# Reordering of tensor-engine slots, conversion-chunk points and LayerNorm points, with two output-projection tiles moved to other PSUM banks

A Trainium2 kernel in raw Bass, reviewed for correctness before it was run.

## The reference

~~~python
import numpy as np
import jax
import jax.numpy as jnp
def _softmax(x, axis=-1):
    return jax.nn.softmax(x, axis=axis)
def _gelu(x):
    return jax.nn.gelu(x, approximate=True)
def _silu(x):
    return jax.nn.silu(x)
def _sigmoid(x):
    return jax.nn.sigmoid(x)
def _layernorm(x, axis=-1, eps=1e-05):
    m = jnp.mean(x, axis=axis, keepdims=True)
    v = jnp.var(x, axis=axis, keepdims=True)
    return (x - m) / jnp.sqrt(v + eps)
def _scatter_add(tgt, idx, src, axis=0):
    return tgt.at[idx].add(src)
def _segment_sum(src, seg, n):
    return jax.ops.segment_sum(src, seg, n)
kernel_name = 'mk_flamingo_gated_d1_seqx_r4_00dab9'
def setup_inputs(seed: int=0):
    np.random.seed(seed)
    _w = jnp.asarray
    def _rec_inputs():
        import jax
        import jax.numpy as jnp
        _rk = jax.random.key(seed)
        x = 7.22e-05 + 1 * jax.random.normal(jax.random.fold_in(_rk, 1), (4, 512, 512), jnp.float32)
        _lenS = 512 - jax.random.randint(jax.random.fold_in(_rk, 7), (4,), 0, max(1, 512 // 4) + 1, jnp.int32)
        _lenS2 = 512 - jax.random.randint(jax.random.fold_in(_rk, 8), (4,), 0, max(1, 512 // 4) + 1, jnp.int32)
        _ctx_512P = jax.random.normal(jax.random.fold_in(_rk, 11), (4, 16, 128), jnp.float32)
        _ctx_512c = jax.random.dirichlet(jax.random.fold_in(_rk, 511), 0.3 * jnp.ones((16,), jnp.float32), (4, 512))
        _ctx_512t = jnp.einsum('bsk,bkd->bsd', _ctx_512c, _ctx_512P)
        _ctx_512t = _ctx_512t * jax.lax.rsqrt(jnp.mean(jnp.square(_ctx_512t)) + 1e-12) * 0.953939
        ctx_512 = -0.000514642 + 1.00011 * (_ctx_512t + 0.3 * jax.random.normal(jax.random.fold_in(_rk, 611), (4, 512, 128), jnp.float32))
        _g = jax.random.normal(jax.random.fold_in(_rk, 9001), (2, 1), jnp.float32)
        _g = jnp.sign(_g) * jnp.maximum(jnp.abs(_g), 1.0) + (_g == 0) * 1.0
        g_xattn = _g[0]
        g_ffn = _g[1]
        return (x, ctx_512, g_xattn, g_ffn)
    x, ctx_512, g_xattn, g_ffn = _rec_inputs()
    def _L0_xattn_setup():
        import jax, jax.numpy as jnp
        import numpy as np
        B, S, H, NH, L = (2, 512, 512, 16, 128)
        HD = H // NH
        key = jax.random.key(seed)
        k1, k2, k3, k4, k5 = jax.random.split(key, 5)
        scale = 0.02
        return {'q': jax.random.normal(k1, (B, S, H), dtype=jnp.float32), 'latent_kv': jax.random.normal(k2, (B, S, L), dtype=jnp.float32), 'Wq': jax.random.normal(k3, (H, H), dtype=jnp.float32) * scale, 'Wkv_expand': jax.random.normal(k4, (2 * H, L), dtype=jnp.float32) * scale, 'Wout': jax.random.normal(k5, (H, H), dtype=jnp.float32) * scale}
    _L0_xattn_all = _L0_xattn_setup()
    _L0_xattn_in = {k: v for k, v in _L0_xattn_all.items() if k in ('Wq', 'Wkv_expand', 'Wout')}
    del _L0_xattn_all
    def _L0_ffn_setup():
        import jax, jax.numpy as jnp
        import numpy as np
        BF16 = jnp.bfloat16
        E4M3 = jnp.float8_e4m3fn
        FEATURES = 512
        HIDDEN = 2048
        B, S = (4, 512)
        def _qdot(x, w, out_dtype=BF16):
            return jnp.dot(x.astype(E4M3), w.astype(E4M3), preferred_element_type=out_dtype)
        key = jax.random.key(seed)
        k1, k2, k3 = jax.random.split(key, 3)
        x = jax.random.normal(k1, (B, S, FEATURES), dtype=BF16)
        w_gating = jax.random.normal(k2, (2, FEATURES, HIDDEN), dtype=jnp.float32) / np.sqrt(FEATURES)
        w_linear = jax.random.normal(k3, (HIDDEN, FEATURES), dtype=jnp.float32) / np.sqrt(HIDDEN)
        return {'x': x, 'w_gating': w_gating, 'w_linear': w_linear}
    _L0_ffn_all = _L0_ffn_setup()
    _L0_ffn_in = {k: v for k, v in _L0_ffn_all.items() if k in ('w_gating', 'w_linear')}
    del _L0_ffn_all
    return {'x': x, 'ctx_512': ctx_512, 'g_xattn': g_xattn, 'g_ffn': g_ffn, 'L0_xattn_Wq': _L0_xattn_in['Wq'], 'L0_xattn_Wkv_expand': _L0_xattn_in['Wkv_expand'], 'L0_xattn_Wout': _L0_xattn_in['Wout'], 'L0_ffn_w_gating': _L0_ffn_in['w_gating'], 'L0_ffn_w_linear': _L0_ffn_in['w_linear']}
def reference(x, ctx_512, g_xattn, g_ffn, L0_xattn_Wq, L0_xattn_Wkv_expand, L0_xattn_Wout, L0_ffn_w_gating, L0_ffn_w_linear):
    import jax
    import jax.numpy as jnp
    def _L0_xattn_ref(q, latent_kv, Wq, Wkv_expand, Wout):
        import jax, jax.numpy as jnp
        import numpy as np
        B, S, H, NH, L = (2, 512, 512, 16, 128)
        HD = H // NH
        b, sq, _ = q.shape
        sk = latent_kv.shape[1]
        qp = q @ Wq.T
        kv = latent_kv @ Wkv_expand.T
        k, v = jnp.split(kv, 2, axis=-1)
        qh = qp.reshape(b, sq, NH, HD).transpose(0, 2, 1, 3)
        kh = k.reshape(b, sk, NH, HD).transpose(0, 2, 1, 3)
        vh = v.reshape(b, sk, NH, HD).transpose(0, 2, 1, 3)
        inv_sqrt_d = 1.0 / jnp.sqrt(jnp.float32(HD))
        scores = jnp.einsum('bhqd,bhkd->bhqk', qh, kh) * inv_sqrt_d
        causal = jnp.tril(jnp.ones((sq, sk), dtype=bool))
        scores = jnp.where(causal, scores, jnp.finfo(scores.dtype).min)
        attn = jax.nn.softmax(scores, axis=-1)
        out = jnp.einsum('bhqk,bhkd->bhqd', attn, vh)
        out = out.transpose(0, 2, 1, 3).reshape(b, sq, H)
        return out @ Wout.T
    def _L0_ffn_ref(x, w_gating, w_linear):
        import jax, jax.numpy as jnp
        import numpy as np
        BF16 = jnp.bfloat16
        E4M3 = jnp.float8_e4m3fn
        FEATURES = 512
        HIDDEN = 2048
        B, S = (4, 512)
        def _qdot(x, w, out_dtype=BF16):
            return jnp.dot(x.astype(E4M3), w.astype(E4M3), preferred_element_type=out_dtype)
        ff_gate = _qdot(x, w_gating[0])
        gate_value = jax.nn.gelu(ff_gate)
        ff1 = _qdot(x, w_gating[1])
        activations = gate_value * ff1
        outputs = _qdot(activations, w_linear)
        return outputs
    x = x + jnp.tanh(g_xattn[0]) * _L0_xattn_ref(_layernorm(x, axis=-1), ctx_512, L0_xattn_Wq, L0_xattn_Wkv_expand, L0_xattn_Wout)
    x = x + jnp.tanh(g_ffn[0]) * _L0_ffn_ref(_layernorm(x, axis=-1), L0_ffn_w_gating, L0_ffn_w_linear)
    return x
_drawn_inputs = setup_inputs
def setup_inputs(seed=0):
    import zlib
    import numpy as np
    out = dict(_drawn_inputs(seed))
    spreads = {}
    factors = {'L0_xattn_Wq': 13.393}
    for name, (base, spread) in spreads.items():
        noise = np.random.default_rng([zlib.crc32(name.encode()), seed]).standard_normal(out[name].shape)
        drawn = base * np.exp(spread * noise) if base else spread * noise
        out[name] = jnp.asarray(drawn.astype(out[name].dtype))
    for name, factor in factors.items():
        out[name] = (out[name] * factor).astype(out[name].dtype)
    return out
~~~

## The kernel before

This version passed the check below.

Parts that the change does not touch are left out, as marked.

~~~python
from contextlib import ExitStack
from itertools import count
import concourse.bass as bass
from concourse import mybir
F32 = mybir.dt.float32
F32R = mybir.dt.float32r
F16 = mybir.dt.float16
BF16 = mybir.dt.bfloat16
FP8 = mybir.dt.float8e4
U16 = mybir.dt.uint16
ALU = mybir.AluOpType
ACT = mybir.ActivationFunctionType
AX = mybir.AxisListType
P = 128
HEADS_IN_GROUP = 4
HD = P // HEADS_IN_GROUP
PARTS = 3 * HD
STACK = PARTS + 2
W_SCALE = -(2.0**-20)
A_SCALE = 2.0**-8
EPS = 1e-5
MASKED = -1.0e30
LEAST_MAGIC = 1.5 * 2.0**-6
BITS_MAGIC = 1.5 * 2.0**30
SLOT = "K Q S00 S01 M0 S10 M1 S11 V0 M2 M3 S20 M4 S21 M5 V1 M6 S30 M7 S31 M8 V2 M9 M10 M11 V3 T".split()
SLOT_1 = "K Q S00 S01 H0 H1 S10 M0 S11 M1 V0 M2 M3 S20 M4 S21 M5 V1 M6 S30 M7 S31 M8 V2 M9 M10 M11 V3 T".split()
SLOT_2 = "H2 H3 K S00 S01 Q S10 M0 S11 M1 V0 M2 M3 S20 M4 S21 M5 V1 M6 S30 M7 S31 M8 V2 M9 M10 M11 V3 T".split()
SLOT_3 = SLOT + ["W0", "W1"]
def flamingo_layer(nc, x, ctxT, g_xattn, g_ffn, wqT, wkvT, woT, w_gating, w_linear, out):
    B, S, D = x.shape
    L = ctxT.shape[1]
    F = w_linear.shape[0]
    TT = S // P
    KD = D // P
    GROUPS = D // P
    FT = F // P
    SCALE = float(HD) ** -0.5
    assert L == P and S == 512 and D == 512 and TT == 4 and GROUPS == 4
    MAX_UNITS = [(q, h, 2) for q in (0, 1) for h in (0, 2)] + [(q, h, 1) for q in (2, 3) for h in range(4)]
    NM = len(MAX_UNITS)
    FULL_RATE = 256
# ... lines 42 to 47 left out
    NC = len(chunks)
    FFN = GROUPS + 1
    places = [(0, u) for u in (-2, -1, 1, 3, 5, 7, 9, 11)]
    places += [(g + 1, u) for g in range(GROUPS) for u in (-2, -1, 2, 4, 6, 7, 9)]
    LATE = len(places)
    places += [(FFN, j) for j in range(12)]
    chunk_after_unit = {place: c for c, place in enumerate(places)}
    assert len(chunk_after_unit) == NC
    RING, LATE_RING = 8, 3
    def chunk_before(c):
        return (c - LATE_RING if c - LATE_RING >= LATE else -1) if c >= LATE else c - RING
    def ring_place(c):
        return RING + c % LATE_RING if c >= LATE else c % RING
# ... lines 61 to 66 left out
    with ExitStack() as stack:
        def sb(name, shape, dt):
            return stack.enter_context(nc.sbuf_tensor(name, shape, dt))
        def sem(name):
            return stack.enter_context(nc.semaphore(name))
# ... lines 72 to 98 left out
        gelu, y_bf = ([half[:, 256 * i:256 * i + 256].bitcast(BF16) for i in range(2)] for half in q_part)
        w_raw = [x_res[:, i, :] for i in range(TT)]
        w_raw += [w_down[:, 8 + 2 * i:10 + 2 * i, :].rearrange("p j f -> p (j f)").bitcast(F32) for i in range(4)]
        w_magic = [big[:, 3584 + 256 * i:3584 + 256 * i + 256].bitcast(BF16) for i in range(2)]
        w_magic.append(sb("w_magic", [P, 512], BF16)[:, :])
        MAGICS = len(w_magic)
        w_raw += [x_tile[0][:, :], x_tile[1][:, :], ctx_raw[:, :]]
        w_magic_late = [k_part[i // 2][:, 256 * (i % 2):256 * (i % 2) + 256].bitcast(BF16) for i in range(MAGICS)]
        def magic_of_chunk(c):
            return (w_magic_late if c >= LATE else w_magic)[c % MAGICS]
        ident = sb("ident", [P, P], F32)
        ident_bf = sb("ident_bf", [P, P], BF16)
        mask_bf = sb("mask_bf", [P, P], BF16)
        ones = sb("ones", [P, HD], F32)
        gate_raw = sb("gate_raw", [P, 2], F32)
        gate = sb("gate", [P, 2], F32)
        stats = sb("stats", [P, 2, 6], F32)
        moments = sb("moments", [P, 2, 2], F32)
        rstd = sb("rstd", [P, 2], F32)
        table_loader = sb("table_loader", [P, 2], F32)
        minus_half = sb("minus_half", [P, 1], F32)
        psum = [stack.enter_context(nc.psum_tensor(f"scoresT{i}", [P, 2, 512], F32)) for i in range(2)]
        work = [stack.enter_context(nc.psum_tensor(f"work{i}", [P, 512], F32)) for i in range(2)]
        ps_att = stack.enter_context(nc.psum_tensor("ps_att", [P, 512], F32))
        ps_sum = stack.enter_context(nc.psum_tensor("ps_sum", [P, 512], F32))
        ps_h2T = [ps_att, ps_sum]
        consts_ready = sem("consts_ready")
        const_step = sem("const_step")
        ones_ready = sem("ones_ready")
        gates_in = sem("gates_in")
        gates_ready = sem("gates_ready")
        wq_in, wkv_in, wo_in = sem("wq_in"), sem("wkv_in"), sem("wo_in")
        w_hi_ready = sem("w_hi_ready")
        w_lo_ready = sem("w_lo_ready")
        chunk_in = [sem(f"chunk_in{i}") for i in range(RING + LATE_RING)]
        magic_step = sem("magic_step")
        magic_ready = sem("magic_ready")
        scaled_ready = sem("scaled_ready")
        conv_step_dve = sem("conv_step_dve")
# ... lines 138 to 151 left out
        v_ps, v_ready = sem("v_ps"), sem("v_ready")
        max_ps, max_ready, maxT_ps, neg_ready = sem("max_ps"), sem("max_ready"), sem("maxT_ps"), sem("neg_ready")
        scores_ps, exp_ready, tri_ready = sem("scores_ps"), sem("exp_ready"), sem("tri_ready")
        pv_done, inverse_ready, att_ready = sem("pv_done"), sem("inverse_ready"), sem("att_ready")
        attT_hi_ready, attT_lo_ready = sem("attT_hi_ready"), sem("attT_lo_ready")
# ... lines 157 to 192 left out
        def _(sp):
# ... lines 194 to 248 left out
            def batch(n, last):
# ... lines 250 to 283 left out
                for tt in range(TT):
                    sp.wait_ge(out_ready, TT * n + tt + 1)
                    sp.dma_start(out[bass.ds(n, 1), P * tt:P * tt + P, :].rearrange("a p d -> (a p) d"),
                                 x_res[:, tt, :]).then_inc(out_stored, 16)
            batch(0, False)
            with sp.Fori(1, B - 1) as n:
# ... lines 290 to 293 left out
        def _(pe):
            def three_products(dst, pairs, first=True, final=True):
                terms = [(a, b) for s_hi, s_lo, m_hi, m_lo in pairs for a, b in
                         ((s_hi, m_hi), (s_hi, m_lo), (s_lo, m_hi))]
# ... lines 298 to 326 left out
            def max_unit(n, g, u):
# ... lines 328 to 330 left out
                if u >= 2:
                    pe.wait_ge(max_ready, NM * number(n, g) + u - 1)
                tt, h0, count = MAX_UNITS[u]
                keys = P * (tt + 1)
# ... lines 335 to 342 left out
            def transpose_max(n, g):
                pe.wait_ge(max_ready, NM * number(n, g) + NM)
                pe.wait_ge(exp_ready, 8 * number(n, g))
                nc.tensor.transpose(psum[1][0:TT * HEADS_IN_GROUP, 0, 0:P], row_max[:, :], ident[:, :]
                                    ).then_inc(maxT_ps, 1)
            def scores_unit(n, g, kt, pair):
                unit = 8 * number(n, g) + 2 * kt + pair
                if kt == 0 and pair == 0:
                    pe.wait_ge(rows_stacked[g % 2], 32 * stack_turn(n, g))
                if kt == 0 and g == 0:
                    pe.wait_ge(act_ready, 2 * FT * n)
                else:
                    pe.wait_ge(exp_ready, unit - 1)
                for i in range(2):
                    h = 2 * pair + i
                    width = max(S - P * kt, FULL_RATE)
                    last = nc.tensor.matmul(psum[pair][:, i, S - width:S],
                                            k_stack[g % 2][0:STACK, h, P * kt:P * kt + P],
                                            q_stack[g % 2][0:STACK, h, S - width:S], start=True, stop=True)
                last.then_inc(scores_ps, 1)
            def values_unit(n, g, kt):
                pe.wait_ge(tri_ready, TT * number(n, g) + kt + 1)
                if kt == 0 and g == 0:
                    pe.wait_ge(v_ready, TT * (n + 1))
                    pe.wait_ge(h2T_ready, TT * n)
                elif kt == 0:
                    pe.wait_ge(att_ready, number(n, g))
                for dst, is_sum in ((ps_att, False), (ps_sum, True)):
                    for h in range(HEADS_IN_GROUP):
                        r = slice(HD * h, HD * h + HD)
                        c = HD * (HEADS_IN_GROUP * g + h)
                        last = nc.tensor.matmul(dst[r, P * kt:S], ones[:, :] if is_sum else values[:, kt, c:c + HD],
                                                probs[kt % 2][:, h, 0:S - P * kt],
                                                start=(kt == 0), stop=(kt == TT - 1), tile_position=(0, HD * h))
                last.then_inc(pv_done, 1)
            def project_out(n, tt, groups):
                t = slice(P * tt, P * tt + P)
                pe.wait_ge(attT_hi_ready, number(n, groups[-1] + 1))
                pe.wait_ge(attT_lo_ready, number(n, groups[-1] + 1))
                last = three_products(work[tt % 2][:, :],
                                      [(attT_hi[:, g, t], attT_lo[:, g, t], wo_hi[:, g, :], wo_lo[:, g, :])
                                       for g in groups], groups[0] == 0, groups[-1] == GROUPS - 1)
                if groups[-1] == GROUPS - 1:
                    last.then_inc(proj_ps, 1)
            def transpose_h2(n, tt):
                pe.wait_ge(h2_ready, TT * n + tt + 1)
                if tt < 2:
                    pe.wait_ge(att_ready, number(n, 4))
                else:
                    pe.wait_ge(h2T_ready, TT * n + tt - 1)
                for k in range(KD):
                    last = nc.tensor.transpose(ps_h2T[tt % 2][:, P * k:P * k + P],
                                               x_tile[tt % 2][:, P * k:P * k + P], ident[:, :])
                last.then_inc(h2T_ps, 1)
            def up(n, j):
                for i, ready in ((0, gate_ps), (1, ff1_ps)):
                    if j < 2:
                        wait_apart(pe, exp_ready, 8 * number(n, 4))
                        pe.wait_ge(h2T_ready, TT * (n + 1))
                    else:
                        wait_apart(pe, act_ready, 2 * (FT * n + j - 2) + 1)
                    for k in range(KD):
                        last = nc.tensor.matmul(psum[i][:, j % 2, :], w_up[:, k, i, P * j:P * j + P], h2T[:, k, :],
                                                start=(k == 0), stop=(k == KD - 1))
                    last.then_inc(ready, 1)
            def down(n, tt):
                for j in range(FT):
                    if tt == 0:
                        pe.wait_ge(act_ready, 2 * (FT * n + j) + 2)
                        if isinstance(n, int) and n == 0:
                            c = NC - FT + j
                            pe.wait_ge(conv_dve, converted_by_dve(c))
                            pe.wait_ge(conv_pool, c + 1 - converted_by_dve(c))
                    last = nc.tensor.matmul(work[tt % 2][:, :], aT[:, j, P * tt:P * tt + P], w_down[:, j, :],
                                            start=(j == 0), stop=(j == FT - 1))
                last.then_inc(y_ps, 1)
            def slot(n, g, order):
                for what in order:
                    kind, arg = what[0], what[1:]
                    if kind == "S":
                        scores_unit(n, g, int(arg[0]), int(arg[1]))
                    elif kind == "V":
                        values_unit(n, g, int(arg))
                    elif kind == "M":
                        u = int(arg)
                        if u == 0 and g == 1 and "H0" in order:
                            pe.wait_ge(hT_lo_ready, TT * (n + 1) + 1)
                        elif u == 1 and g == 1 and "H0" in order:
                            pe.wait_ge(hT_lo_ready, TT * (n + 1) + 2)
                        elif u == 0 and "K" in order:
                            pe.wait_ge(k_lo_ready, number(n, g + 3))
                        elif u == 1 and "K" in order:
                            pe.wait_ge(q_lo_ready, number(n, g + 3))
                        elif u < 2:
                            pe.wait_ge(max_ready, NM * number(n, g + 1))
                        max_unit(n, g + 1, u)
                    elif kind == "T":
                        transpose_max(n, g + 1)
                    elif kind == "H":
                        tt = int(arg)
                        if tt == 0:
                            pe.wait_ge(k_lo_ready, number(n, 4))
                        elif tt == 1:
                            pe.wait_ge(q_lo_ready, number(n, 4))
                        else:
                            pe.wait_ge(max_ready, NM * number(n, g + 1))
                        transpose_h1(n + 1, tt)
                    elif kind == "K":
                        if g == 0 and isinstance(n, int) and n == 0:
                            pe.wait_ge(k_lo_ready, 2)
                        elif g == 0:
                            pe.wait_ge(y_ready, TT * n - 1)
                        elif g == 2:
                            pe.wait_ge(hT_lo_ready, TT * (n + 1) + 3)
                        project_keys(n, g + 2)
                    elif kind == "Q":
                        if g == 0 and isinstance(n, int) and n == 0:
                            pe.wait_ge(q_lo_ready, 2)
                        elif g == 0:
                            pe.wait_ge(y_ready, TT * n)
                        elif g == 2:
                            pe.wait_ge(hT_lo_ready, TT * (n + 1) + 4)
                        else:
                            pe.wait_ge(max_ready, NM * number(n, g + 1))
                        project_queries(n, g + 2)
                    elif kind == "W":
                        tt = int(arg)
                        pe.wait_ge(max_ready, NM * number(n, 5))
                        project_values(n + 1, tt)
            pe.wait_ge(consts_ready, 3)
# ... lines 473 to 485 left out
            for tt in range(TT):
                if tt == 0:
                    pe.wait_ge(k_lo_ready, 1)
                elif tt == 1:
                    pe.wait_ge(q_lo_ready, 1)
                else:
                    pe.wait_ge(v_ready, tt - 1)
                project_values(0, tt)
            for u in range(NM):
                if u < 2:
                    pe.wait_ge(v_ready, 3 + u)
# ... lines 497 to 501 left out
            pe.wait_ge(w_lo_ready, 3)
            def batch(n, last):
                slot(n, 0, SLOT)
                slot(n, 1, SLOT if last else SLOT_1)
                slot(n, 2, [s for s in SLOT if s not in ("K", "Q")] if last else SLOT_2)
                slot(n, 3, [s for s in SLOT_3 if s[0] in "SV"] if last else SLOT_3)
                for tt in range(2):
                    if not last:
                        pe.wait_ge(v_ready, TT * (n + 1) + 1 + tt)
                    project_out(n, tt, range(GROUPS - 1))
                for tt in range(2):
                    project_out(n, tt, [GROUPS - 1])
                for tt in (2, 3):
                    pe.wait_ge(x2_ready, TT * n + tt - 1)
                    project_out(n, tt, range(GROUPS))
                    transpose_h2(n, tt - 2)
                if not last:
                    for tt in (2, 3):
                        pe.wait_ge(x2_ready, TT * n + tt + 1)
                        project_values(n + 1, tt)
                pe.wait_ge(neg_ready, 2 * number(n, 4 if last else 5))
                transpose_h2(n, 2)
                transpose_h2(n, 3)
                if isinstance(n, int) and n == 0:
                    pe.wait_ge(conv_dve, converted_by_dve(LATE - 1))
                    pe.wait_ge(conv_pool, LATE - converted_by_dve(LATE - 1))
                for j in range(FT):
                    up(n, j)
                for tt in range(TT):
                    if tt >= 2:
                        pe.wait_ge(y_ready, TT * n + tt - 1)
                    elif not last:
                        pe.wait_ge(v_ready, TT * (n + 1) + 3 + tt)
                    down(n, tt)
# ... lines 536 to 540 left out
        def _(act):
# ... lines 542 to 546 left out
            def hT_tile(n, tt):
                act.wait_ge(h1T_ps, TT * n + tt + 1)
                copy(hT_hi[:, :, P * tt:P * tt + P], work[tt % 2][:, :].rearrange("p (k t) -> p k t", k=KD),
                     hT_hi_ready)
            def keys_hi(n, g):
# ... lines 552 to 562 left out
            def values_tile(n, tt):
                act.wait_ge(v_ps, TT * n + tt + 1)
                copy(values[:, tt, :], work[tt % 2][:, :], v_ready)
            def exp_unit(n, g, kt, pair):
                act.wait_ge(scores_ps, 8 * number(n, g) + 2 * kt + pair + 1)
                if kt >= 2 and pair == 0:
                    act.wait_ge(pv_done, TT * number(n, g) + kt - 1)
                q = S - P * kt
                nc.scalar.activation(probs[kt % 2][:, 2 * pair:2 * pair + 2, 0:q], psum[pair][:, :, P * kt:S],
                                     ACT.Exp, scale=SCALE).then_inc(exp_ready, 1)
            def attT_part(n, g):
                act.wait_ge(att_ready, number(n, g) + 1)
                copy(attT_hi[:, g, :], att[:, :], attT_hi_ready)
            def h2T_tile(n, tt):
                wait_apart(act, h2T_ps, TT * n + tt + 1)
                nc.scalar.activation(h2T[:, :, P * tt:P * tt + P], ps_h2T[tt % 2][:, :].rearrange("p (k t) -> p k t", k=KD),
                                     ACT.Copy, saturate=False).then_inc(h2T_ready, 1)
            def scale_chunk(group, u):
                if (group, u) not in chunk_after_unit:
                    return
                c = chunk_after_unit[group, u]
                act.wait_ge(magic_ready, c + 1)
                raw = w_raw[ring_place(c)]
                nc.scalar.activation(raw, raw, ACT.Copy, scale=-W_SCALE).then_inc(scaled_ready, 1)
                coming = c + RING - 2
                if coming < LATE:
                    before = chunk_before(coming)
                    if before >= 0 and is_dve_chunk(before):
                        act.wait_ge(conv_dve, converted_by_dve(before))
                    elif before >= 0:
                        act.wait_ge(conv_pool, before + 1 - converted_by_dve(before))
                    load_chunk(nc.scalar, coming)
            UNITS_AFTER = {(1, 0): (0,), (1, 1): (1, 2, 3), (2, 0): (4,), (2, 1): (5, 6), (3, 0): (7,),
                           (3, 1): range(8, NM)}
            def slot(n, g, last):
                if g == 2 and not last:
                    hT_tile(n + 1, 2)
                    hT_tile(n + 1, 3)
                first = isinstance(n, int) and n == 0
                if first:
                    scale_chunk(g + 1, -2)
                if g < 2 or not last:
                    keys_hi(n, g + 2)
                if first:
                    scale_chunk(g + 1, -1)
                if g < 2 or (g == 3 and not last):
                    queries_hi(n, g + 2)
                for kt in range(TT):
                    for pair in range(2):
                        exp_unit(n, g, kt, pair)
                        if first and kt >= 1:
                            for u in UNITS_AFTER[kt, pair]:
                                scale_chunk(g + 1, u)
                    if kt == 0 and g == 2 and not last:
                        queries_hi(n, g + 2)
                    if kt == 0 and g == 1 and not last:
                        hT_tile(n + 1, 0)
                        hT_tile(n + 1, 1)
                    if kt == 0 and g >= 1:
                        attT_part(n, g - 1)
                    if kt == 1 and g == 1 and not last:
                        act.wait_ge(k_ps, number(n, 4))
                        split_ctx(n + 1)
# ... lines 626 to 630 left out
            act.wait_ge(gates_in, 32)
            nc.scalar.activation(gate[:, :], gate_raw[:, :], ACT.Tanh).then_inc(gates_ready, 1)
            for tt in range(TT):
                hT_tile(0, tt)
            scale_chunk(0, -2)
            keys_hi(0, 0)
            scale_chunk(0, -1)
            queries_hi(0, 0)
            for tt in range(TT):
                values_tile(0, tt)
            for u in range(NM):
                scale_chunk(0, u)
            act.wait_ge(wo_in, 16)
            copy(wo_hi[:, :, :].rearrange("p k o -> p (k o)"), wo_raw, w_hi_ready)
            keys_hi(0, 1)
            queries_hi(0, 1)
            def batch(n, last):
                for g in range(GROUPS):
                    slot(n, g, last)
                if not last:
                    values_tile(n + 1, 0)
                    values_tile(n + 1, 1)
                nc.scalar.activation(table_loader[:, 0:1], gate[:, 0:1], ACT.Gelu_apprx_tanh)
                attT_part(n, GROUPS - 1)
                h2T_tile(n, 0)
# ... lines 656 to 658 left out
                    values_tile(n + 1, 3)
                h2T_tile(n, 2)
                h2T_tile(n, 3)
                for j in range(FT):
                    if j == 0 and not last:
                        wait_apart(act, q_stacked[1], 48 * stack_turn(n, 5))
                    act.wait_ge(gate_ps, FT * n + j + 1)
                    if j >= 2:
                        act.wait_ge(act_ready, 2 * (FT * n + j - 2) + 1)
                    nc.scalar.activation(gelu[j % 2], psum[0][:, j % 2, :], ACT.Gelu_apprx_tanh,
                                         scale=1.0 / W_SCALE).then_inc(gelu_ready, 1)
                    if isinstance(n, int) and n == 0:
                        scale_chunk(FFN, j)
                nc.scalar.activation(table_loader[:, 1:2], gate[:, 0:1], ACT.Exp)
                for tt in range(TT):
                    act.wait_ge(y_ps, TT * n + tt + 1)
                    if tt >= 2:
                        act.wait_ge(out_ready, TT * n + tt - 1)
                    nc.scalar.activation(y_bf[tt % 2], work[tt % 2][:, :], ACT.Copy,
                                         scale=1.0 / (W_SCALE * A_SCALE)).then_inc(y_ready, 1)
            batch(0, False)
            with act.Fori(1, B - 1) as n:
                batch(n, False)
            batch(B - 1, True)
        @block.vector
        def _(dve):
            def subtract(dst, a, b, done):
                nc.vector.tensor_tensor(dst, a, b, ALU.subtract).then_inc(done, 1)
            def statistics(src, i, made, before):
                nc.vector.bn_stats(stats[:, i, :], src).then_inc(made, 1)
                wait_apart(dve, made, 2 * before + 1)
                nc.vector.bn_aggr(moments[:, i, :], stats[:, i, :]).then_inc(made, 1)
            def normal(src, dst, i, rstd_made, done, before):
                dve.wait_ge(rstd_made, 2 * before + 2)
                nc.vector.tensor_scalar(dst, src, moments[:, i, 0:1], rstd[:, i:i + 1], ALU.subtract, ALU.mult
                                        ).then_inc(done, 1)
            def statistics_1(n, tt):
# ... lines 696 to 707 left out
            def queries_low(n, g):
                dve.wait_ge(q_hi_ready, number(n, g) + 1)
                subtract(q_part[1][:, :], work[1][:, :], q_part[0][:, :].bitcast(F32), q_lo_ready)
            def max_unit(n, g, u):
                tt, h0, count = MAX_UNITS[u]
                keys = P * (tt + 1)
                width = max(keys, FULL_RATE)
                if u == 0 and not (isinstance(n, int) and n == 0 and g == 0):
                    dve.wait_ge(maxT_ps, number(n, g))
                dve.wait_ge(max_ps, NM * number(n, g) + u + 1)
                nc.vector.reduce_max(row_max[:, :].rearrange("p (h t) -> p h t", t=TT)[:, h0:h0 + count, tt],
                                     work[u % 2][:, 0:count * width].rearrange("p (h k) -> p h k", h=count)[:, :, 0:keys],
                                     AX.X).then_inc(max_ready, 1)
            def negated_max(n, g):
                src = psum[1][0:TT * HEADS_IN_GROUP, 0, 0:P]
                dve.wait_ge(maxT_ps, number(n, g) + 1)
                if not (isinstance(n, int) and n == 0 and g == 0):
                    dve.wait_ge(rows_stacked[(g - 1) % 2], 32 * stack_turn(n, g - 1))
                nc.vector.tensor_scalar(neg_hi[:, :], src, -1.0, None, ALU.mult).then_inc(neg_ready, 1)
                dve.wait_ge(neg_ready, 2 * number(n, g) + 1)
                nc.vector.scalar_tensor_tensor(out=neg_lo[:, :], in0=src, scalar=-1.0, in1=neg_hi[:, :].bitcast(F32),
                                               op0=ALU.mult, op1=ALU.subtract).then_inc(neg_ready, 1)
            def divide(n, g):
                dve.wait_ge(pv_done, TT * number(n, g) + TT)
                dve.wait_ge(attT_lo_ready, number(n, g))
                nc.vector.reciprocal(att[:, :], ps_sum[:, :]).then_inc(inverse_ready, 1)
                dve.wait_ge(inverse_ready, number(n, g) + 1)
                nc.vector.tensor_tensor(att[:, :], ps_att[:, :], att[:, :], ALU.mult).then_inc(att_ready, 1)
            def add_attention(n, tt):
                if tt == 0:
                    dve.wait_ge(x_res_in, 16 * (n + 1))
                dve.wait_ge(proj_ps, TT * n + tt + 1)
                nc.vector.scalar_tensor_tensor(out=x_res[:, tt, :], in0=work[tt % 2][:, :], scalar=gate[:, 0:1],
                                               in1=x_res[:, tt, :], op0=ALU.mult, op1=ALU.add).then_inc(x2_ready, 1)
            def statistics_2(n, tt):
                dve.wait_ge(x2_ready, TT * n + tt + 1)
                statistics(x_res[:, tt, :], tt % 2, ln2_moments, TT * n + tt)
            def normal_2(n, tt):
                if tt >= 2:
                    dve.wait_ge(h2T_ps, TT * n + tt - 1)
                normal(x_res[:, tt, :], x_tile[tt % 2][:, :], tt % 2, ln2_rstd, h2_ready, TT * n + tt)
            def activations(n, j):
                dve.wait_ge(ff1_ps, FT * n + j + 1)
                dve.wait_ge(gelu_ready, FT * n + j + 1)
                nc.vector.scalar_tensor_tensor(out=aT[:, j, :], in0=psum[1][:, j % 2, :], scalar=A_SCALE / W_SCALE,
                                               in1=gelu[j % 2], op0=ALU.mult, op1=ALU.mult).then_inc(act_ready, 1)
                dve.wait_ge(act_ready, 2 * (FT * n + j) + 1)
                bits = aT[:, j, :].bitcast(U16)
                nc.vector.tensor_scalar(bits, bits, BITS_MAGIC, BITS_MAGIC, ALU.add, ALU.subtract
                                        ).then_inc(act_ready, 1)
            def prepare_chunk(group, u):
# ... lines 759 to 765 left out
                if before >= 0 and is_dve_chunk(before):
                    dve.wait_ge(conv_dve, converted_by_dve(before))
                elif before >= 0:
                    dve.wait_ge(conv_pool, before + 1 - converted_by_dve(before))
                if c == LATE:
# ... lines 771 to 773 left out
                dve.wait_ge(magic_step, c + 1)
                nc.vector.tensor_scalar(magic, magic, LEAST_MAGIC, None, ALU.max).then_inc(magic_ready, 1)
                if c >= 1 and c != LATE and is_dve_chunk(c - 1):
                    round_chunk(nc.vector, dve, c - 1, conv_step_dve, conv_dve)
                if c in (LATE - 1, NC - 1) and is_dve_chunk(c):
                    round_chunk(nc.vector, dve, c, conv_step_dve, conv_dve)
            for i in range(2):
                nc.vector.memset(k_stack[i][PARTS:PARTS + 2, :, :].bitcast(F32), 1.0).then_inc(ones_ready, 1)
            for tt in (0, 1):
                statistics_1(0, tt)
# ... lines 784 to 801 left out
            queries_low(0, 0)
            for u in range(NM):
                max_unit(0, 0, u)
                prepare_chunk(0, u)
            negated_max(0, 0)
            dve.wait_ge(w_hi_ready, 3)
            subtract(wo_lo[:, :, :].rearrange("p k o -> p (k o)"), wo_raw,
# ... lines 809 to 811 left out
            def slot(n, g, last):
                prepare = g < 2 and not last
                first = isinstance(n, int) and n == 0
                if first:
                    prepare_chunk(g + 1, -2)
                if g < 2 or not last:
                    keys_low(n, g + 2)
                if first:
                    prepare_chunk(g + 1, -1)
                if g < 2 or not last:
                    queries_low(n, g + 2)
                if g == 1 and not last:
                    hT_low(n + 1, 0)
                    hT_low(n + 1, 1)
                for u in range(NM):
                    if g < 3 or not last:
                        max_unit(n, g + 1, u)
                    if first:
                        prepare_chunk(g + 1, u)
                    for i, u_stats, u_normal in ((0, 2, 5), (1, 6, 9)):
                        if u == u_stats and prepare:
                            statistics_1(n + 1, 2 * g + i)
                        elif u == u_normal and prepare:
                            normal_1(n + 1, 2 * g + i)
                if g < 3 or not last:
                    negated_max(n, g + 1)
                if g == 1 and not last:
                    hT_low(n + 1, 2)
                    hT_low(n + 1, 3)
                divide(n, g)
            def batch(n, last):
                for g in range(GROUPS):
                    slot(n, g, last)
                for first in (0, 2):
                    for tt in (first, first + 1):
                        add_attention(n, tt)
                        statistics_2(n, tt)
                    for tt in (first, first + 1):
                        normal_2(n, tt)
                for j in range(FT):
                    activations(n, j)
                    if isinstance(n, int) and n == 0:
                        prepare_chunk(FFN, j)
                for tt in range(TT):
                    dve.wait_ge(y_ready, TT * n + tt + 1)
                    nc.vector.scalar_tensor_tensor(out=x_res[:, tt, :], in0=y_bf[tt % 2], scalar=gate[:, 1:2],
                                                   in1=x_res[:, tt, :], op0=ALU.mult, op1=ALU.add
                                                   ).then_inc(out_ready, 1)
            dve.wait_ge(gates_ready, 1)
# ... lines 861 to 865 left out
        def _(pool):
# ... lines 867 to 895 left out
            inverse_deviation(ln1_moments, ln1_rstd, 0, 3)
            def convert_chunks(group, units):
                for u in units:
                    if (group, u) in chunk_after_unit and not is_dve_chunk(chunk_after_unit[group, u]):
                        round_chunk(nc.gpsimd, pool, chunk_after_unit[group, u], conv_step_pool, conv_pool)
            convert_chunks(0, range(-2, NM))
            def batch(n, last):
                first = isinstance(n, int) and n == 0
                for g in range(GROUPS):
                    if first:
                        convert_chunks(g + 1, (-2, -1))
                    for kt in range(TT):
                        wait_apart(pool, exp_ready, 8 * number(n, g) + 2 * kt + 2)
                        tile = probs[kt % 2][:, :, 0:P]
                        nc.gpsimd.affine_select(out=tile, in_=tile, compare_op=ALU.is_ge, fill=0.0, base=0,
                                                pattern=[[0, HEADS_IN_GROUP], [1, P]], channel_multiplier=-1
                                                ).then_inc(tri_ready, 1)
                        if kt == 0 and g >= 1:
                            attT_low(n, g - 1)
                        if first:
                            convert_chunks(g + 1, ((0, 1), (2, 3, 4), (5, 6, 7), range(8, NM))[kt])
                        if g == 1 and kt == 1 and not last:
                            ctx_low(n + 1)
                        if g < 2 and kt in (1, 2) and not last:
                            inverse_deviation(ln1_moments, ln1_rstd, n + 1, 2 * g + kt - 1)
                attT_low(n, GROUPS - 1)
                for tt in range(TT):
                    inverse_deviation(ln2_moments, ln2_rstd, n, tt)
                if first:
                    convert_chunks(FFN, range(FT))
            batch(0, False)
            with pool.Fori(1, B - 1) as n:
                batch(n, False)
            batch(B - 1, True)
def kernel(x, ctx_512, g_xattn, g_ffn, L0_xattn_Wq, L0_xattn_Wkv_expand, L0_xattn_Wout, L0_ffn_w_gating,
# ... lines 931 to 953 left out
    for name, a in host.items():
        a = _np.ascontiguousarray(a)
        arrays[f"in_{name}_dram"] = a
        args.append(nc.dram_tensor(f"in_{name}_dram", a.shape, _mybir.dt.from_np(a.dtype), kind="ExternalInput").ap())
    shape = tuple(_np.asarray(x).shape)
    out = nc.dram_tensor("out_0_dram", shape, _mybir.dt.float32, kind="ExternalOutput").ap()
# ... lines 960 to 963 left out
~~~

## The change

The change tightens the software pipeline of the fused gated cross-attention and FFN layer. Output-projection tiles 2 and 3 go to the two banks of `psum[0]`, which are idle after the last exponentials, so the tensor engine need not wait for tiles 0 and 1 to leave `work`. Max units, the third transpose of the next batch's normalized input, the value projections and the max transpose move to places where their operands are already there. Weight-chunk scaling, LayerNorm statistics and the last negated max are shifted to match, so that no engine holds up another.

~~~diff
--- before.py
+++ after.py
@@ -21,12 +21,13 @@
 EPS = 1e-5
 MASKED = -1.0e30
 LEAST_MAGIC = 1.5 * 2.0**-6
 BITS_MAGIC = 1.5 * 2.0**30
-SLOT = "K Q S00 S01 M0 S10 M1 S11 V0 M2 M3 S20 M4 S21 M5 V1 M6 S30 M7 S31 M8 V2 M9 M10 M11 V3 T".split()
-SLOT_1 = "K Q S00 S01 H0 H1 S10 M0 S11 M1 V0 M2 M3 S20 M4 S21 M5 V1 M6 S30 M7 S31 M8 V2 M9 M10 M11 V3 T".split()
-SLOT_2 = "H2 H3 K S00 S01 Q S10 M0 S11 M1 V0 M2 M3 S20 M4 S21 M5 V1 M6 S30 M7 S31 M8 V2 M9 M10 M11 V3 T".split()
-SLOT_3 = SLOT + ["W0", "W1"]
+MIDDLE = "S11 V0 M2 M3 S20 M4 S21 M5 V1 M6 S30 M7 M8 S31 M9 V2 M10 M11 V3"
+SLOT = ("K Q S00 S01 M0 S10 M1 " + MIDDLE + " T").split()
+SLOT_1 = ("K Q S00 S01 H0 H1 S10 M0 M1 " + MIDDLE + " H2 T").split()
+SLOT_2 = ("H3 K S00 S01 Q S10 M0 M1 " + MIDDLE + " T").split()
+SLOT_3 = ("K Q S00 S01 S10 M0 M1 " + MIDDLE + " W0 W1 T").split()
 def flamingo_layer(nc, x, ctxT, g_xattn, g_ffn, wqT, wkvT, woT, w_gating, w_linear, out):
     B, S, D = x.shape
     L = ctxT.shape[1]
     F = w_linear.shape[0]
@@ -121,8 +122,9 @@
         work = [stack.enter_context(nc.psum_tensor(f"work{i}", [P, 512], F32)) for i in range(2)]
         ps_att = stack.enter_context(nc.psum_tensor("ps_att", [P, 512], F32))
         ps_sum = stack.enter_context(nc.psum_tensor("ps_sum", [P, 512], F32))
         ps_h2T = [ps_att, ps_sum]
+        ps_proj = [work[0][:, :], work[1][:, :], psum[0][:, 0, :], psum[0][:, 1, :]]
         consts_ready = sem("consts_ready")
         const_step = sem("const_step")
         ones_ready = sem("ones_ready")
         gates_in = sem("gates_in")
@@ -378,9 +380,9 @@
             def project_out(n, tt, groups):
                 t = slice(P * tt, P * tt + P)
                 pe.wait_ge(attT_hi_ready, number(n, groups[-1] + 1))
                 pe.wait_ge(attT_lo_ready, number(n, groups[-1] + 1))
-                last = three_products(work[tt % 2][:, :],
+                last = three_products(ps_proj[tt],
                                       [(attT_hi[:, g, t], attT_lo[:, g, t], wo_hi[:, g, :], wo_lo[:, g, :])
                                        for g in groups], groups[0] == 0, groups[-1] == GROUPS - 1)
                 if groups[-1] == GROUPS - 1:
                     last.then_inc(proj_ps, 1)
@@ -443,8 +445,10 @@
                         if tt == 0:
                             pe.wait_ge(k_lo_ready, number(n, 4))
                         elif tt == 1:
                             pe.wait_ge(q_lo_ready, number(n, 4))
+                        elif tt == 2:
+                            pe.wait_ge(max_ready, NM * number(n, g + 1) + NM - 1)
                         else:
                             pe.wait_ge(max_ready, NM * number(n, g + 1))
                         transpose_h1(n + 1, tt)
                     elif kind == "K":
@@ -510,15 +514,15 @@
                         pe.wait_ge(v_ready, TT * (n + 1) + 1 + tt)
                     project_out(n, tt, range(GROUPS - 1))
                 for tt in range(2):
                     project_out(n, tt, [GROUPS - 1])
+                pe.wait_ge(exp_ready, 8 * number(n, 4) - 1)
                 for tt in (2, 3):
-                    pe.wait_ge(x2_ready, TT * n + tt - 1)
                     project_out(n, tt, range(GROUPS))
                     transpose_h2(n, tt - 2)
                 if not last:
                     for tt in (2, 3):
-                        pe.wait_ge(x2_ready, TT * n + tt + 1)
+                        pe.wait_ge(x2_ready, TT * n + tt - 1)
                         project_values(n + 1, tt)
                 pe.wait_ge(neg_ready, 2 * number(n, 4 if last else 5))
                 transpose_h2(n, 2)
                 transpose_h2(n, 3)
@@ -591,27 +595,24 @@
                         act.wait_ge(conv_dve, converted_by_dve(before))
                     elif before >= 0:
                         act.wait_ge(conv_pool, before + 1 - converted_by_dve(before))
                     load_chunk(nc.scalar, coming)
-            UNITS_AFTER = {(1, 0): (0,), (1, 1): (1, 2, 3), (2, 0): (4,), (2, 1): (5, 6), (3, 0): (7,),
-                           (3, 1): range(8, NM)}
+            UNITS_AFTER = {(0, 0): (-1,), (2, 0): (2, 3), (2, 1): (4,), (3, 0): (5, 6), (3, 1): range(7, NM)}
             def slot(n, g, last):
                 if g == 2 and not last:
                     hT_tile(n + 1, 2)
                     hT_tile(n + 1, 3)
                 first = isinstance(n, int) and n == 0
-                if first:
-                    scale_chunk(g + 1, -2)
                 if g < 2 or not last:
                     keys_hi(n, g + 2)
                 if first:
-                    scale_chunk(g + 1, -1)
+                    scale_chunk(g + 1, -2)
                 if g < 2 or (g == 3 and not last):
                     queries_hi(n, g + 2)
                 for kt in range(TT):
                     for pair in range(2):
                         exp_unit(n, g, kt, pair)
-                        if first and kt >= 1:
+                        if first and (kt, pair) in UNITS_AFTER:
                             for u in UNITS_AFTER[kt, pair]:
                                 scale_chunk(g + 1, u)
                     if kt == 0 and g == 2 and not last:
                         queries_hi(n, g + 2)
@@ -667,9 +668,9 @@
                         act.wait_ge(act_ready, 2 * (FT * n + j - 2) + 1)
                     nc.scalar.activation(gelu[j % 2], psum[0][:, j % 2, :], ACT.Gelu_apprx_tanh,
                                          scale=1.0 / W_SCALE).then_inc(gelu_ready, 1)
                     if isinstance(n, int) and n == 0:
-                        scale_chunk(FFN, j)
+                        scale_chunk(FFN, j - 1)
                 nc.scalar.activation(table_loader[:, 1:2], gate[:, 0:1], ACT.Exp)
                 for tt in range(TT):
                     act.wait_ge(y_ps, TT * n + tt + 1)
                     if tt >= 2:
@@ -736,9 +737,9 @@
             def add_attention(n, tt):
                 if tt == 0:
                     dve.wait_ge(x_res_in, 16 * (n + 1))
                 dve.wait_ge(proj_ps, TT * n + tt + 1)
-                nc.vector.scalar_tensor_tensor(out=x_res[:, tt, :], in0=work[tt % 2][:, :], scalar=gate[:, 0:1],
+                nc.vector.scalar_tensor_tensor(out=x_res[:, tt, :], in0=ps_proj[tt], scalar=gate[:, 0:1],
                                                in1=x_res[:, tt, :], op0=ALU.mult, op1=ALU.add).then_inc(x2_ready, 1)
             def statistics_2(n, tt):
                 dve.wait_ge(x2_ready, TT * n + tt + 1)
                 statistics(x_res[:, tt, :], tt % 2, ln2_moments, TT * n + tt)
@@ -827,19 +828,21 @@
                     if g < 3 or not last:
                         max_unit(n, g + 1, u)
                     if first:
                         prepare_chunk(g + 1, u)
-                    for i, u_stats, u_normal in ((0, 2, 5), (1, 6, 9)):
+                    for i, u_stats, u_normal in ((0, 0, 2), (1, 4, 7)) if g == 0 else ((0, 3, 5), (1, 6, 8)):
                         if u == u_stats and prepare:
                             statistics_1(n + 1, 2 * g + i)
                         elif u == u_normal and prepare:
                             normal_1(n + 1, 2 * g + i)
-                if g < 3 or not last:
+                if g < 3:
                     negated_max(n, g + 1)
                 if g == 1 and not last:
                     hT_low(n + 1, 2)
                     hT_low(n + 1, 3)
                 divide(n, g)
+                if g == 3 and not last:
+                    negated_max(n, g + 1)
             def batch(n, last):
                 for g in range(GROUPS):
                     slot(n, g, last)
                 for first in (0, 2):
@@ -912,9 +915,9 @@
                                                 ).then_inc(tri_ready, 1)
                         if kt == 0 and g >= 1:
                             attT_low(n, g - 1)
                         if first:
-                            convert_chunks(g + 1, ((0, 1), (2, 3, 4), (5, 6, 7), range(8, NM))[kt])
+                            convert_chunks(g + 1, ((0, 1), (2, 3), (4, 5, 6), range(7, NM))[kt])
                         if g == 1 and kt == 1 and not last:
                             ctx_low(n + 1)
                         if g < 2 and kt in (1, 2) and not last:
                             inverse_deviation(ln1_moments, ln1_rstd, n + 1, 2 * g + kt - 1)
~~~

## The check

The check is the build for the chip, then a run in the instruction-level simulator with its race detector on. The run must end, and the outputs must be finite and agree with the reference within bounds. The ways it can end:

A. it passes
B. a data race: two accesses to the same memory (SBUF, PSUM or DRAM) that nothing orders, a PSUM bank conflict among them
C. a semaphore race: a wait that different increments can meet, or an increment or clear that is not ordered with a wait and can change what the wait sees
D. deadlock or hang: instructions wait on each other for ever, whether the build finds the cycle, the simulator stops, or the run times out
E. NaN or inf turns up in an output or on the way
F. wrong values: finite, but they differ from the reference by more than the check allows
G. a read of memory that was never written or still holds another tile's data, or an access out of bounds
H. the build refuses the kernel: no space, an operand or instruction that the hardware rules do not allow, or a check of the builder such as low-precision accumulation
I. the chip stops the program with an error

## The review, before the run

**New use of `psum[0]` (riskiest).** `project_out` for tt 2 and 3 writes `ps_proj[2]` and `ps_proj[3]`.
- The earlier reader is `exp_unit(n, 3, 3, 0)`, unit 6 of its group. `pe.wait_ge(exp_ready, 8 * number(n, 4) - 1)` needs seven exponentials of group 3, so unit 6 is included.
- The new reader is `add_attention`, after `proj_ps`, which still counts tiles 0, 1, 2, 3 in order.
- The next writer is `up(n, 0)` or `up(n, 1)`, behind `h2T_ready` of `TT * (n + 1)`. That follows `h2_ready` of tile 3, hence `normal_2(3)`, hence `statistics_2`, which waits on `x2_ready` for tiles 2 and 3. The order is closed.
- Each index of `psum[0]` is one 2 KiB bank, so writing tile 3 while tile 2 is read is no bank conflict. Each tile opens its own accumulation group.

**`work` banks.**
- `project_values(n+1, 2)` and `(n+1, 3)` now wait for `x2_ready` of 4n+1 and 4n+2. These are the reads of `work[0]` and `work[1]` by tiles 0 and 1, now the last ones.
- `down` still waits for `v_ready`; in the last batch the `h2T_ready` chain covers it.
- M units from 2 up wait for `u - 1` reductions wherever they stand.
- H2 in `SLOT_1` waits for `NM - 1` = 11 reductions, so M10, the last user of `work[0]`, is read. T then waits for all 12.
- H3 waits for all 12. K and Q in slot 2 wait for `hT_lo_ready` +3 and +4.
- K in slots 1 and 3 has no wait of its own, but the slot before ends in T, which waited for all maxima.
- W0 and W1 wait for all 12, and they follow V3, so `values` is not overwritten early.

**`psum[1]` and the negated max.** T waits for every exponential. In slot 3 `divide` now comes before `negated_max`. `divide` needs only V3 and `attT_lo_ready`, neither of which needs the negated max. `up` stays behind `neg_ready` of `2 * number(n, 5)`.

**Chunk scaling, batch 0.** Units per slot are -2, -1, 2, 4, 6, 7, 9.
- `UNITS_AFTER` plus the explicit -2 covers each once, in order. The Pool ranges (0,1), (2,3), (4,5,6), 7.., with the separate (-2, -1) ahead of them, cover the same set.
- DVE rounds chunk c-1 while preparing c. Unit 4 needs unit 2 scaled after exp 20, and S20 precedes M4. Unit 6 needs exp 21, and S21 precedes M5. Unit 7 needs exp 30, and S30 precedes M7. Unit 9 needs exp 31, and S31 precedes M9. No cycle.
- S31 now stands behind M8, which needs seven reductions; no DVE wait before max 6 needs S31.
- In the FFN, `scale_chunk(FFN, j - 1)` covers 0..11 at j = 1..12, and -1 returns at once. If DVE rounds chunk 11 immediately, it waits for gelu 12. That needs only `activations(10)`, already done.

**LayerNorm points.**
- Slot 0 normalizes tile 0 after max 2. Its `rstd` comes from Pool at kt 1, possibly behind chunk unit 2. DVE prepares that chunk before the normalize, and exp 20 needs only V0 and S20, behind M3, which needs two maxima. It resolves.
- Tile 1 at u = 7 and tile 3 at u = 8 wait on Pool's kt 2, possibly behind unit 6, scaled after exp 30. This also resolves.
- The order stats, normalize, next tile is unchanged, so `stats`, `moments` and `rstd` are reused as before.

**Least trust.** SP's batch body is not shown. Tile 1's statistics moved from u = 6 to u = 4. If SP issued that x load behind stacking that waits for S31, DVE would stop before M7 could go. Tile 0 at u = 2 in the old version could not have depended on S31, and both buffers free early, so the two loads very likely go out together. Tile 2's statistics move later, which is safe.

**Numerics and build.** The arithmetic is the same, on same-shaped [128, 512] fp32 operands. The filtered lists for the last batch keep only valid items.

Chances: A 86, B 4, C 1, D 6, E 0.5, F 1, G 0.5, H 1, I 0.

Forecast: A.

## The result

The version passed the check.

## Which parts matter

Each of these was run through the same check:

- the change without its part at lines 382 to 515 (from `last = three_products(work[tt % 2][:, :],`) of the kernel before: failed with a data race ("PsumBankConflict: PSUM bank conflict (core 0): DVE READ(work0) and the earlier PE WRITE(work0) both use PSUM bank 4, partitions 0-31, and nothing orders them: the earlier instruction is PE instruction #294 and engine DVE is only synchronized with PE instructions through #280. Two engines may not access one 2048-byte PSUM bank within the same 32-partition quadrant at the same time, reads included and whether or not their bytes overlap (here partitions 0-127 on PE and 0-127 on DVE): the bank is one single-ported RAM per partition and the hardware does not ")
- the change without its part at lines 520 to 603 (from `pe.wait_ge(x2_ready, TT * n + tt + 1)`) of the kernel before: failed with a data race ("RaceCondition: Single-core race (core 0) / READ(x_res) without proper synchronization with prior op WRITE(x_res) which is Activation instruction #34, but this READ is only synchronized with Activation instructions through #33. / Prior Instruction I-3736 : ACT Activation wait:S[magic_ready]>=9 out=[dt.float32@x_res_set:[[2048, 128], [1, 512]]] in=[dt.float32@x_res_set:[[2048, 128], [1, 512]], 0, 0.00000095367431640625, 0] func=ActivationFunctionType.Copy  update:S[scaled_ready]++1")

## Why

**H2 before T in `SLOT_1`.** H2 used to lead slot 2, behind the T of slot 1, and T waits for all twelve maxima. It now stands between V3 and T.

H2 fills `work[0]`, which `hT_tile` reads as `work[tt % 2]`. The last max unit in that bank is M10, since units use `work[u % 2]`. M11 waits only for `u - 1` = 10 reductions, so it does not cover reduction 10. The new branch does: `pe.wait_ge(max_ready, NM * number(n, g + 1) + NM - 1)` asks for 11.

The first run with a part left out supports this. Without that branch, H2 falls to the `else`, `NM * number(n, g + 1)`, which only covers the maxima of the previous slot. The tool reported a bank conflict between a DVE read and an earlier PE write of `work0`.

That run also put back the old project-out target and its old wait. That wait, `x2_ready` of `TT * n + 1` for tile 2, still orders `work[0]` against the add of tile 0. The adds of tiles 2 and 3 in that run still read `ps_proj`, hence `psum[0]`, so they are not the read of `work0` either. H2 against reduction 10 is therefore the place that fits. The PE numbers in the message cannot be counted out, because the body of the PE `max_unit` is partly left out.

**Scaling points on ScalarE.** Each chunk must be scaled exactly once, because `scale_chunk` multiplies `raw` in place and increments `scaled_ready`. The new code scales -2 after `keys_hi`, and -1 after exponential (0, 0) through `UNITS_AFTER`.

The second run put back the old map and the old early call for -2, but kept the later call as -2. So -2 was scaled twice and -1 never.

The message names `magic_ready` >= 9, which is c = 8. That is `places[8]` = (1, -2), held in `w_raw[0]`, which is tile 0 of `x_res`. The second scaling reads `raw` in place, and `scale_chunk` has no wait that orders it after the write of the first. That this is the READ of the message is inferred.

**Project-out tiles 2 and 3 in `psum[0]`.** They must follow `exp_unit(n, 3, 3, 0)`, the seventh exponential of group 3. `pe.wait_ge(exp_ready, 8 * number(n, 4) - 1)` asks for seven.

The order also holds by another path. `project_out` of the last group waits for `attT_hi_ready`, which follows `att_ready`, `pv_done` and V3. V3 waits for `tri_ready`, and Pool raises that for kt = 3 only after all eight exponentials. A smaller count in the new wait would probably not have raced (not run).

Tiles 2 and 3 lie in different 2 KiB banks, so the add of tile 2 may overlap the matmuls of tile 3. `up` waits for `h2T_ready` of `TT * (n + 1)`, which lies behind both adds.

**`work` after project-out.** Only tiles 0 and 1 use `work` now. `x2_ready` of `TT * n + tt - 1` gives 4n+1 for `work[0]` and 4n+2 for `work[1]`, exactly those two adds. Had the tiles stayed in `work`, this wait would have been two short for the reads of tiles 2 and 3 (not run alone).

**`negated_max` after `divide` in slot 3.** `divide` needs V3 and `attT_lo_ready`; neither needs the negated max. `up` writes `psum[1]` only after `neg_ready` of `2 * number(n, 5)`; the last batch, whose slot 3 has no negated max, waits for `2 * number(n, 4)`.

**Not settled.** No run isolates the `exp_ready` wait, the `x2_ready` wait, the LayerNorm points, the Pool ranges, the FFN shift by one or the move of `negated_max`. For these the pass of the whole version and the code are the evidence. The second run also put back the older, stricter `x2_ready` wait, which says nothing about the new one.

## On a chip

The pass does not show that the new order is faster on a chip; nothing shown measures time. The bank order matters there too: the Trainium skill's page "PSUM — Partial Sum Buffer" says hardware does not arbitrate a collision but raises an error and may return wrong data.

## The review in hindsight

The forecast was right. The step that decided it was the bank count for `work`: "H2 in `SLOT_1` waits for `NM - 1` = 11 reductions, so M10, the last user of `work[0]`, is read." The first run with a part left out failed on `work0`, as that step would lead one to expect.

The line "`UNITS_AFTER` plus the explicit -2 covers each once, in order" was the second one that mattered. The other run broke exactly that.

One small flaw: for `psum[0]` the review credits only the new `exp_ready` wait. The chain from V3 through `tri_ready` to `att_ready` and `attT_hi_ready` already orders tiles 2 and 3 behind all eight exponentials. The earlier read in the risk it ranked first was therefore guarded twice, while H2, which has no second guard in the code shown, got one line further down.

## What to carry to other kernels

When an instruction moves ahead of a step that waited for everything, find the last reader of its bank and check that a wait of its own, an earlier wait of its engine that still stands ahead of it, or another path covers that reader; H2 moved ahead of T and needed 11 of 12 reductions. When in-place steps are moved between several call places, list each index and check that it runs exactly once, since a doubled step raises its semaphore early and can write again under a reader already released.
